# An early crossbar DMA transpose of the bf16 identity into the first FFN transpose buffer, issued at the head of the sync queue's attention work

A Trainium2 kernel in raw Bass, reviewed for correctness before it was run.

## The reference

~~~python
import numpy as np
import jax
import jax.numpy as jnp
def _softmax(x, axis=-1):
    return jax.nn.softmax(x, axis=axis)
def _gelu(x):
    return jax.nn.gelu(x, approximate=True)
def _silu(x):
    return jax.nn.silu(x)
def _sigmoid(x):
    return jax.nn.sigmoid(x)
def _layernorm(x, axis=-1, eps=1e-05):
    m = jnp.mean(x, axis=axis, keepdims=True)
    v = jnp.var(x, axis=axis, keepdims=True)
    return (x - m) / jnp.sqrt(v + eps)
def _scatter_add(tgt, idx, src, axis=0):
    return tgt.at[idx].add(src)
def _segment_sum(src, seg, n):
    return jax.ops.segment_sum(src, seg, n)
kernel_name = 'mk_xattn_ffn_d1_seqx_r4_0b0915'
def setup_inputs(seed: int=0):
    np.random.seed(seed)
    _w = jnp.asarray
    def _rec_inputs():
        import jax
        import jax.numpy as jnp
        _rk = jax.random.key(seed)
        x = -0.0002928 + 1 * jax.random.normal(jax.random.fold_in(_rk, 1), (16, 128, 256), jnp.float32)
        _lenS = 128 - jax.random.randint(jax.random.fold_in(_rk, 7), (16,), 0, max(1, 128 // 4) + 1, jnp.int32)
        _lenS2 = 128 - jax.random.randint(jax.random.fold_in(_rk, 8), (16,), 0, max(1, 128 // 4) + 1, jnp.int32)
        _ctx_1024P = jax.random.normal(jax.random.fold_in(_rk, 11), (16, 16, 256), jnp.float32)
        _ctx_1024c = jax.random.dirichlet(jax.random.fold_in(_rk, 511), 0.3 * jnp.ones((16,), jnp.float32), (16, 128))
        _ctx_1024t = jnp.einsum('bsk,bkd->bsd', _ctx_1024c, _ctx_1024P)
        _ctx_1024t = _ctx_1024t * jax.lax.rsqrt(jnp.mean(jnp.square(_ctx_1024t)) + 1e-12) * 0.953939
        ctx_1024 = -1.39393e-06 + 0.999914 * (_ctx_1024t + 0.3 * jax.random.normal(jax.random.fold_in(_rk, 611), (16, 128, 256), jnp.float32))
        return (x, ctx_1024)
    x, ctx_1024 = _rec_inputs()
    def _L0_xattn_setup():
        import jax, jax.numpy as jnp
        import numpy as np
        N_HEADS = 16
        EMBED = 256
        HEAD_DIM = EMBED // N_HEADS
        key = jax.random.key(seed)
        ks = jax.random.split(key, 11)
        B, S, E = (2, 512, EMBED)
        s = 1.0 / np.sqrt(E)
        return {'q': jax.random.normal(ks[0], (B, S, E), jnp.float32), 'k': jax.random.normal(ks[1], (B, S, E), jnp.float32), 'v': jax.random.normal(ks[2], (B, S, E), jnp.float32), 'Wq': jax.random.normal(ks[3], (E, E), jnp.float32) * s, 'bq': jax.random.normal(ks[4], (E,), jnp.float32) * s, 'Wk': jax.random.normal(ks[5], (E, E), jnp.float32) * s, 'bk': jax.random.normal(ks[6], (E,), jnp.float32) * s, 'Wv': jax.random.normal(ks[7], (E, E), jnp.float32) * s, 'bv': jax.random.normal(ks[8], (E,), jnp.float32) * s, 'Wp': jax.random.normal(ks[9], (E, E), jnp.float32) * s, 'bp': jax.random.normal(ks[10], (E,), jnp.float32) * s}
    _L0_xattn_all = _L0_xattn_setup()
    _L0_xattn_in = {k: v for k, v in _L0_xattn_all.items() if k in ('Wq', 'bq', 'Wk', 'bk', 'Wv', 'bv', 'Wp', 'bp')}
    del _L0_xattn_all
    def _L0_ffn_setup():
        import jax, jax.numpy as jnp
        import numpy as np
        B, S, N_EMBD = (4, 1024, 256)
        HIDDEN = 4 * N_EMBD
        M_BITS_FC = 3
        M_BITS_PROJ = 3
        BLOCK_K = 32
        def block_quant(v, m_bits, bk):
            *lead, K = v.shape
            vb = v.reshape(*lead, K // bk, bk)
            amax = jnp.max(jnp.abs(vb), axis=-1, keepdims=True)
            tiny = jnp.asarray(2.0 ** (-126), v.dtype)
            e = jnp.floor(jnp.log2(jnp.maximum(amax, tiny)))
            scale = jnp.exp2(e - m_bits)
            q = jnp.round(vb / scale) * scale
            q = vb + jax.lax.stop_gradient(q - vb)
            return q.reshape(v.shape)
        def lowprec_linear(x, w, b, m_bits, bk):
            xq = block_quant(x, m_bits, bk)
            wq = block_quant(w, m_bits, bk)
            return jnp.einsum('bsk,nk->bsn', xq, wq) + b
        key = jax.random.key(seed)
        k0, k1, k2 = jax.random.split(key, 3)
        x = jax.random.normal(k0, (B, S, N_EMBD), jnp.float32)
        w_fc = jax.random.normal(k1, (HIDDEN, N_EMBD), jnp.float32) * (1.0 / np.sqrt(N_EMBD))
        b_fc = jnp.zeros((HIDDEN,), jnp.float32)
        w_proj = jax.random.normal(k2, (N_EMBD, HIDDEN), jnp.float32) * (1.0 / np.sqrt(HIDDEN))
        b_proj = jnp.zeros((N_EMBD,), jnp.float32)
        return {'x': x, 'w_fc': w_fc, 'b_fc': b_fc, 'w_proj': w_proj, 'b_proj': b_proj}
    _L0_ffn_all = _L0_ffn_setup()
    _L0_ffn_in = {k: v for k, v in _L0_ffn_all.items() if k in ('w_fc', 'b_fc', 'w_proj', 'b_proj')}
    del _L0_ffn_all
    return {'x': x, 'ctx_1024': ctx_1024, 'L0_xattn_Wq': _L0_xattn_in['Wq'], 'L0_xattn_bq': _L0_xattn_in['bq'], 'L0_xattn_Wk': _L0_xattn_in['Wk'], 'L0_xattn_bk': _L0_xattn_in['bk'], 'L0_xattn_Wv': _L0_xattn_in['Wv'], 'L0_xattn_bv': _L0_xattn_in['bv'], 'L0_xattn_Wp': _L0_xattn_in['Wp'], 'L0_xattn_bp': _L0_xattn_in['bp'], 'L0_ffn_w_fc': _L0_ffn_in['w_fc'], 'L0_ffn_b_fc': _L0_ffn_in['b_fc'], 'L0_ffn_w_proj': _L0_ffn_in['w_proj'], 'L0_ffn_b_proj': _L0_ffn_in['b_proj']}
def reference(x, ctx_1024, L0_xattn_Wq, L0_xattn_bq, L0_xattn_Wk, L0_xattn_bk, L0_xattn_Wv, L0_xattn_bv, L0_xattn_Wp, L0_xattn_bp, L0_ffn_w_fc, L0_ffn_b_fc, L0_ffn_w_proj, L0_ffn_b_proj):
    import jax
    import jax.numpy as jnp
    def _L0_xattn_ref(q, k, v, Wq, bq, Wk, bk, Wv, bv, Wp, bp):
        import jax, jax.numpy as jnp
        import numpy as np
        N_HEADS = 16
        EMBED = 256
        HEAD_DIM = EMBED // N_HEADS
        B, Sq, E = q.shape
        Skv = k.shape[1]
        qh = q @ Wq.T + bq
        kh = k @ Wk.T + bk
        vh = v @ Wv.T + bv
        qh = qh.reshape(B, N_HEADS, Sq, HEAD_DIM)
        kh = kh.reshape(B, N_HEADS, Skv, HEAD_DIM)
        vh = vh.reshape(B, N_HEADS, Skv, HEAD_DIM)
        scale = 1.0 / jnp.sqrt(jnp.float32(HEAD_DIM))
        scores = jnp.einsum('bhqd,bhkd->bhqk', qh, kh) * scale
        causal = jnp.triu(jnp.ones((Sq, Sq), bool), k=1)
        scores = jnp.where(causal, -jnp.inf, scores)
        attn = jax.nn.softmax(scores, axis=-1)
        out = jnp.einsum('bhqk,bhkd->bhqd', attn, vh)
        out = out.reshape(B, Sq, E)
        return out @ Wp.T + bp
    def _L0_ffn_ref(x, w_fc, b_fc, w_proj, b_proj):
        import jax, jax.numpy as jnp
        import numpy as np
        B, S, N_EMBD = (4, 1024, 256)
        HIDDEN = 4 * N_EMBD
        M_BITS_FC = 3
        M_BITS_PROJ = 3
        BLOCK_K = 32
        def block_quant(v, m_bits, bk):
            *lead, K = v.shape
            vb = v.reshape(*lead, K // bk, bk)
            amax = jnp.max(jnp.abs(vb), axis=-1, keepdims=True)
            tiny = jnp.asarray(2.0 ** (-126), v.dtype)
            e = jnp.floor(jnp.log2(jnp.maximum(amax, tiny)))
            scale = jnp.exp2(e - m_bits)
            q = jnp.round(vb / scale) * scale
            q = vb + jax.lax.stop_gradient(q - vb)
            return q.reshape(v.shape)
        def lowprec_linear(x, w, b, m_bits, bk):
            xq = block_quant(x, m_bits, bk)
            wq = block_quant(w, m_bits, bk)
            return jnp.einsum('bsk,nk->bsn', xq, wq) + b
        h = lowprec_linear(x, w_fc, b_fc, M_BITS_FC, BLOCK_K)
        h = jax.nn.gelu(h, approximate=False)
        return lowprec_linear(h, w_proj, b_proj, M_BITS_PROJ, BLOCK_K)
    x = x + _L0_xattn_ref(_layernorm(x, axis=-1), ctx_1024, ctx_1024, L0_xattn_Wq, L0_xattn_bq, L0_xattn_Wk, L0_xattn_bk, L0_xattn_Wv, L0_xattn_bv, L0_xattn_Wp, L0_xattn_bp)
    x = x + _L0_ffn_ref(_layernorm(x, axis=-1), L0_ffn_w_fc, L0_ffn_b_fc, L0_ffn_w_proj, L0_ffn_b_proj)
    return x
_drawn_inputs = setup_inputs
def setup_inputs(seed=0):
    import zlib
    import numpy as np
    out = dict(_drawn_inputs(seed))
    spreads = {'L0_ffn_b_fc': (0.0, 0.1), 'L0_ffn_b_proj': (0.0, 0.1)}
    factors = {}
    for name, (base, spread) in spreads.items():
        noise = np.random.default_rng([zlib.crc32(name.encode()), seed]).standard_normal(out[name].shape)
        drawn = base * np.exp(spread * noise) if base else spread * noise
        out[name] = jnp.asarray(drawn.astype(out[name].dtype))
    for name, factor in factors.items():
        out[name] = (out[name] * factor).astype(out[name].dtype)
    return out
~~~

## The kernel before

This version passed the check below.

Parts that the change does not touch are left out, as marked.

~~~python
from contextlib import ExitStack
import concourse.bass as bass
from concourse import mybir
B, S, E = 16, 128, 256
NH, HD = 16, 16
HID, BLK, MBITS = 1024, 32, 3
P = 128
RPH = S // NH
NJ = E // HD
NPAIR = B // 2
PT = 2 * S
KC = E // P
EPS = 1e-5
BIG = 1e30
SCALE = HD ** -0.5
TINY = 2.0 ** -126
MAGIC = 1.5 * 2.0 ** (23 - MBITS)
NG, NM = 4, 4
NW = 4
def build_program(nc, x, ctx, Wq, bq, Wk, bk, Wv, bv, Wp, bp, w_fc, b_fc, w_proj, b_proj, out):
    f32, bf16, i32 = mybir.dt.float32, mybir.dt.bfloat16, mybir.dt.int32
    ALU, ACT, AX = mybir.AluOpType, mybir.ActivationFunctionType, mybir.AxisListType
    x_v = x.rearrange("b s e -> s b e")
    ctx_v = ctx.rearrange("b s e -> s b e")
    out_v = out.rearrange("b s e -> s b e")
    es = ExitStack()
    with es:
        def sb(name, shape, dt=f32):
            return es.enter_context(nc.sbuf_tensor(name, shape, dt))
        def sem(name):
            return es.enter_context(nc.semaphore(name))
        ident_f = sb("ident_f", [P, P])
        ident_b = sb("ident_b", [P, P], bf16)
        ones_b = sb("ones_b", [65, P], bf16)
        mask_q = sb("mask_q", [P, 2, P], bf16)
        col_i = sb("col_i", [P, P], i32)
        col_f = sb("col_f", [P, P])
        colt_i = sb("colt_i", [P, P], i32)
        colt_f = sb("colt_f", [P, P])
        row_i = sb("row_i", [P, 1], i32)
        row_lo = sb("row_lo", [P, 1], i32)
        row_hi = sb("row_hi", [P, 1], i32)
        row_f = sb("row_f", [P, 1])
        rlo_f = sb("rlo_f", [P, 1])
        rhi_f = sb("rhi_f", [P, 1])
        rowt_f = sb("rowt_f", [P, 1])
        neg_half = sb("neg_half", [P, 2])
        tick = sb("tick", [P, 1])
        wT = sb("wT", [P, 3, KC, KC, P])
        wpT = sb("wpT", [P, KC, E])
        bias = sb("bias", [P, 3, KC])
        bias_q = sb("bias_q", [P, KC])
        BP, BF, BO, BN = 0, E, E + HID, 2 * E + HID
        b_rows = sb("b_rows", [BN // P, P])
        b_rest = sb("b_rest", [BN // P, P])
        b_part = [sb(f"b_part{n}", [BN // P, P], bf16) for n in range(3)]
        bpart = sb("bpart", [65, BN], bf16)
        fc_rows = sb("fc_rows", [P, HID // P, E])
        pj_rows = sb("pj_rows", [P, KC, HID])
        fc_q = sb("fc_q", [P, HID // P, E], bf16)
        pj_q = sb("pj_q", [P, KC, HID], bf16)
        wfcT = sb("wfcT", [P, KC, HID], bf16)
        wpjT = sb("wpjT", [P, HID // P, E], bf16)
        w_amax = sb("w_amax", [P, HID * KC // BLK // 4])
        w_exp = sb("w_exp", [P, HID * KC // BLK // 4])
        w_mag = [sb(f"w_mag{n}", [P, HID * KC // BLK]) for n in range(2)]
        X = sb("X", [P, B, E])
        XQ = sb("XQ", [P, B, E], bf16)
        cbuf = [sb(f"cbuf{n}", [P, 2, E]) for n in range(2)]
        st1 = sb("st1", [P, 2, 6])
        mv1 = sb("mv1", [P, 2, 2])
        ve1 = sb("ve1", [P, 2])
        rs1 = sb("rs1", [P, 2])
        xn = sb("xn", [P, 2, E])
        xnT = sb("xnT", [P, KC, PT])
        cT = sb("cT", [P, KC, PT])
        full = [sb(f"full{t}", [P, KC * PT]) for t in range(3)]
        QS = [sb(f"QS{n}", [P, NJ // KC * P]) for n in range(2)]
        KS = [sb(f"KS{n}", [P, NJ // KC * P]) for n in range(2)]
        QC = [sb(f"QC{n}", [P, 2 * NM, P]) for n in range(2)]
        VS = [sb(f"VS{n}", [P, NJ // KC * P // 2]) for n in range(2)]
        w_rows = sb("w_rows", [P, 3, KC, E])
        wp_rows = sb("wp_rows", [P, KC, E])
        wp_perm = sb("wp_perm", [P, KC, KC, P])
        V1 = [sb(f"V1{n}", [P, NM, NG, 2, 2 * HD]) for n in range(2)]
        negm = sb("negm", [P, 4, 2, 2])
        prob = sb("prob", [P, 4, 2, 2, P])
        probT = sb("probT", [P, 4, 2, 2, P])
        oT = sb("oT", [P, NJ, 2, 4, RPH])
        oden = [sb(f"oden{n}", [P, NG, KC, 2, P // NG]) for n in range(2)]
        lden = sb("lden", [P, KC * 2 * P])
        rden = sb("rden", [P, KC * 2 * P])
        den1 = sb("den1", [P, 2 * PT // NG // NM])
        rden1 = sb("rden1", [P, 2 * PT // NG // NM])
        off1 = lden
        off2 = sb("off2", [P, KC * 2 * P])
        nout = sb("nout", [P, KC * 2 * P])
        onrm = sb("onrm", [P, KC, 2, P])
        st2 = sb("st2", [P, 2, 6])
        mv2 = sb("mv2", [P, 2, 2])
        ve2 = sb("ve2", [P, 2])
        rs2 = sb("rs2", [P, 2])
        xn2 = sb("xn2", [P, 2, E])
        xr2 = sb("xr2", [P, 2, E])
        x_amax = sb("x_amax", [P, 2 * E // BLK])
        x_exp = sb("x_exp", [P, 2 * E // BLK])
        x_mag = sb("x_mag", [P, 2 * E // BLK])
        xqT = [sb(f"xqT{n}", [P, KC, P], bf16) for n in range(2)]
        hrn = [sb(f"hrn{n}", [P, HID]) for n in range(2)]
        hq = [sb(f"hq{n}", [P, HID], bf16) for n in range(2)]
        h_amax = sb("h_amax", [P, HID // BLK])
        h_exp = sb("h_exp", [P, HID // BLK])
        h_mag = [sb(f"h_mag{n}", [P, HID // BLK]) for n in range(2)]
        hqT = [sb(f"hqT{n}", [P, HID // P, P], bf16) for n in range(2)]
        res = [m[:, 0:E] for m in full[0:2]]
        s_banks = es.enter_context(nc.psum_tensor("s_banks", [P, NG, 512], f32))
        bank = [s_banks[:, n, :] for n in range(NG)]
        bank += [es.enter_context(nc.psum_tensor(f"bank{n}", [P, 512], f32)) for n in range(4, 8)]
        t_bank, work0, work1, out_b = bank[4:8]
        down_b, exp_b = bank[6], bank[7]
        names = """x0_in x1_in x_in c0_in c1_in wq_in wk_in wv_in wp_in bias_in brow_in fc_in pj_in
            iota v1_set qs_set warm perm_set row_cast col_cast row_bits wT_in wT_out wp_permuted b_parts b_moved ones_set
            bpart_set bn1 ag1 eps1 pow1 xn_ready tx_done tx_copied tc_done tc_copied
            proj_done proj_copied q_stacked k_stacked v_stacked q_apart bias_scaled
            s_done max_done exp_done pt_done pt_copied av_done v_done v_copied
            o_copied o_moved den_moved rden_out rden_moved lden_done rden_done newton onrm_done y_done y_copied
            bn2 ag2 eps2 pow2 xn2_done amax2 exp2 mag2 round2 xq_done
            w_amax_done w_exp_done w_mag_done w_round fc_ready wtr_done wtr_copied
            tq_done tq_copied f1_done gelu_done h_amax_done h_exp_done h_mag_done h_round hq_done
            th_done th_copied f2_done f2_copied res_done last_res stored0 stored1""".split()
        sm = {n: sem(n) for n in names}
        def quant_exp(eng, dst, src):
            return eng.tensor_scalar(dst.bitcast(i32), src.bitcast(i32), 0x7F800000, None, ALU.bitwise_and)
        def quant_mag(eng, dst, src):
            return eng.tensor_scalar(dst, src, TINY, MAGIC, ALU.max, ALU.mult)
        LAST_OUT = 5
        def hid_b(par):
            return s_banks[:, 2 * par:2 * par + 2, :]
        def apart():
            nc.vector.memset(tick[:, :], 0.0)
        def blocks(ap):
            return ap.rearrange("p (k b) -> p k b", b=BLK)
        def spread(ap, n):
            return ap.unsqueeze(2).to_broadcast([P, n, BLK])
        def v_heads(m):
            return slice(m, m + NM * (P - 1) + 1, NM)
        def y_bank(p):
            return out_b if p == NPAIR - 1 else work1 if p > NPAIR - 4 else work0
        def c_bank(p):
            return out_b if p == 0 else work1
        def x_bank(p):
            return t_bank if p == 0 else work1
        def proj_bank(p, t):
            return work0 if p else (work0, work1, out_b)[t]
        def half_bank(n):
            return bank[5 - n]
        def weight_bank(n):
            return work1 if n == 1 else work0
        def q_bank(t):
            return work0[:, t * P:(t + 1) * P] if t < 2 else t_bank[:, 0:P]
        def pt_bank(k):
            return t_bank
        block = es.enter_context(nc.Block())
        scratch = nc.dram_tensor("rden_scratch", (NG * 8 * P,), f32, kind="Internal").ap()
        def steps(eng, step):
            for i in range(NPAIR):
                step(i, i % 2, i == 0, i == NPAIR - 1)
        def ahead(i):
            return type(i) is not int or i < NPAIR - 2
        def tiles(eng, tile):
            for t in range(B):
                tile(t, t % 2, t == 0, t == B - 1)
        @block.sync
        def _(sp):
            for t, (W, arrived) in enumerate(((Wk, sm["wk_in"]), (Wq, sm["wq_in"]), (Wv, sm["wv_in"]))):
                for c in range(KC):
                    sp.dma_start(w_rows[:, t, c, :],
                                 W.rearrange("(j c d) e -> c d j e", c=KC, d=HD)[c]).then_inc(arrived, 16)
            with nc.allow_non_contiguous_dma(reason="biases, one element per partition"):
                for t, bb in enumerate((bk, bq, bv)):
                    for c in range(KC):
                        sp.dma_start(bias[:, t, c:c + 1],
                                     bb.rearrange("(j c d o) -> c d j o", c=KC, d=HD, o=1)[c]).then_inc(sm["bias_in"], 16)
            sp.dma_start(wp_rows[:, :, :], Wp.rearrange("(a p) e -> p a e", p=P)).then_inc(sm["wp_in"], 16)
            for bb, at, w in ((bp, BP, E), (b_fc, BF, HID), (b_proj, BO, E)):
                sp.dma_start(b_rows[at // P:(at + w) // P, :], bb.rearrange("(r n) -> r n", n=P)).then_inc(sm["brow_in"], 16)
            def stack_rows(p, par, t):
                to, arrived = ((KS, sm["k_stacked"]), (QS, sm["q_stacked"]))[t]
                sp.wait_ge(sm["proj_copied"], 3 * p + t + 1)
                for g in range(NG):
                    if p or t == 0 or g == NG - 1:
                        sp.dma_start(to[par][32 * g:32 * g + HD, :], full[t][:, g * P:(g + 1) * P])\
                          .then_inc(arrived, 16)
            def stack_values(p, par):
                sp.wait_ge(sm["proj_copied"], 3 * p + 3)
                for n in range(2 * NG):
                    sp.dma_start(VS[par][HD * n:HD * n + HD, :], full[2][:, n * 64:(n + 1) * 64])\
                      .then_inc(sm["v_stacked"], 16)
            def load_ctx(p, par):
                sp.wait_ge(sm["tc_done"], p + 1)
                sp.dma_start(cbuf[par][:, :, :], ctx_v[:, bass.ds(2 * p + 4, 2), :]).then_inc(sm[f"c{par}_in"], 16)
            stack_rows(0, 0, 0)
            sp.wait_ge(sm["qs_set"], 2)
            stack_rows(0, 0, 1)
            stack_values(0, 0)
            sp.dma_start(fc_rows[:, :, :], w_fc.rearrange("(a p) e -> p a e", p=P)).then_inc(sm["fc_in"], 16)
            load_ctx(0, 0)
            load_ctx(1, 1)
            sp.wait_ge(sm["bpart_set"], 1)
            sp.wait_ge(sm["b_parts"], 4)
            for n in range(3):
                sp.dma_start(bpart[32 * n:32 * n + 1, :], b_part[n][:, :]).then_inc(sm["b_moved"], 16)
            def move_out(p):
                sp.wait_ge(sm["o_copied"], 2 * p + 2)
                if p:
                    sp.wait_ge(sm["onrm_done"], p)
                for g in range(NG):
                    for n in range(2):
                        lo = 32 * g + HD * n
                        sp.dma_start(oden[n][:, g, :, :, :].rearrange("p c b x -> p (c b x)"),
                                     oT[lo:lo + HD, :, :, :, :].rearrange("p j b k r -> p (j b k r)"))\
                          .then_inc(sm["o_moved"], 16)
            def move_last():
                sp.wait_ge(sm["o_copied"], 2 * NPAIR)
                sp.wait_ge(sm["onrm_done"], NPAIR - 1)
                for g in range(NG):
                    sp.dma_start(den1[32 * g:32 * g + 32, :],
                                 oT[32 * g + HD:32 * g + HD + 1, :, :, :, :].rearrange("p j b k r -> p (j b k r)"))\
                      .then_inc(sm["den_moved"], 16)
                for g in range(NG):
                    sp.dma_start(oden[0][:, g, :, :, :].rearrange("p c b x -> p (c b x)"),
                                 oT[32 * g:32 * g + HD, :, :, :, :].rearrange("p j b k r -> p (j b k r)"))\
                      .then_inc(sm["o_moved"], 16)
                sp.wait_ge(sm["newton"], 3 * NPAIR - 2)
                sp.dma_start(scratch.rearrange("(p c) -> p c", c=32), rden1[:, :]).then_inc(sm["rden_out"], 16)
                sp.wait_ge(sm["rden_out"], 16)
                for g in range(NG):
                    sp.dma_start(rden[:, g * P:(g + 1) * P],
                                 scratch[g * 8 * P:(g + 1) * 8 * P].unsqueeze(0).to_broadcast([HD, 8 * P]))\
                      .then_inc(sm["rden_moved"], 16)
            def step(i, par, first, last):
                if not last:
                    if not first:
                        sp.wait_ge(sm["s_done"], NW * i)
                    stack_rows(i + 1, 1 - par, 0)
                if not first:
                    move_out(i - 1)
                if not last:
                    if not first:
                        sp.wait_ge(sm["q_apart"], i)
                    stack_rows(i + 1, 1 - par, 1)
                    if not first:
                        sp.wait_ge(sm["v_done"], i)
                    stack_values(i + 1, 1 - par)
                if first:
                    sp.dma_start(pj_rows[:, :, :], w_proj.rearrange("(a p) e -> p a e", p=P))\
                      .then_inc(sm["pj_in"], 16)
                if i < NPAIR - 4:
                    load_ctx(i + 2, par)
            for i in range(NPAIR):
                step(i, i % 2, i == 0, i == NPAIR - 1)
            move_last()
            def tile(t, par, first, last):
                if t < B - 2:
                    sp.wait_ge(sm["res_done"], t + 1)
                else:
                    sp.wait_ge(sm["last_res"], t - B + 3)
                sp.dma_start(out_v[:, bass.ds(t, 1), :], res[par]).then_inc(sm[f"stored{par}"], 16)
            tiles(sp, tile)
            for par in range(2):
                sp.wait_ge(sm[f"stored{par}"], 8 * B)
        @block.scalar
        def _(act):
            act.dma_start(X[:, 0:2, :], x_v[:, 0:2, :]).then_inc(sm["x0_in"], 16)
            act.dma_start(cbuf[0][:, :, :], ctx_v[:, 0:2, :]).then_inc(sm["c0_in"], 16)
            act.dma_start(X[:, 2:4, :], x_v[:, 2:4, :]).then_inc(sm["x1_in"], 16)
            act.dma_start(cbuf[1][:, :, :], ctx_v[:, 2:4, :]).then_inc(sm["c1_in"], 16)
            def copy_proj(p, t):
                act.wait_ge(sm["proj_done"], 3 * p + t + 1)
                if type(p) is not int or p:
                    stacked, n_dma = ((sm["k_stacked"], NG), (sm["q_stacked"], NG), (sm["v_stacked"], 2 * NG))[t]
                    act.wait_ge(stacked, 16 * n_dma * p)
                for c in range(KC):
                    src = proj_bank(p, t)[:, c * PT:(c + 1) * PT]
                    if t < 2:
                        ins = nc.scalar.activation(
                            full[t][:, :].rearrange("p (g n c r) -> p c g n r", g=NG, n=2 * NM, c=KC)[:, c],
                            src.rearrange("p (g n r) -> p g n r", g=NG, n=2 * NM), ACT.Identity,
                            bias=(bias_q[:, c:c + 1] if t else bias[:, t, c:c + 1]), scale=(SCALE if t else 1.0))
                    else:
                        for b in range(2):
                            ins = nc.scalar.activation(
                                full[t][:, :].rearrange("p (g b c r m) -> p b c g r m", g=NG, b=2, c=KC,
                                                        r=RPH)[:, b, c],
                                src.rearrange("p (g b m r) -> p b g r m", g=NG, r=RPH, b=2)[:, b],
                                ACT.Identity, bias=bias[:, t, c:c + 1])
                ins.then_inc(sm["proj_copied"], 1)
            def copy_tx(p):
                act.wait_ge(sm["tx_done"], p + 1)
                if p:
                    act.wait_ge(sm["proj_done"], 3 * p - 1)
                nc.scalar.copy(xnT[:, :, :].rearrange("p k t -> p (k t)"), x_bank(p)[:, :]).then_inc(sm["tx_copied"], 1)
            def copy_tc(p):
                act.wait_ge(sm["tc_done"], p + 1)
                if p:
                    act.wait_ge(sm["proj_done"], 3 * p)
                nc.scalar.copy(cT[:, :, :].rearrange("p k t -> p (k t)"), c_bank(p)[:, :]).then_inc(sm["tc_copied"], 1)
            def copy_v(i, par):
                act.wait_ge(sm["v_done"], i + 1)
                if i > 1:
                    act.wait_ge(sm["av_done"], NW * (i - 1))
                nc.scalar.copy(V1[par][:, :, :, :, 0:HD].rearrange("p m g b d -> p (m g b) d"),
                              work1[:, :].rearrange("p (h d) -> p h d", d=HD)).then_inc(sm["v_copied"], 1)
            nc.scalar.preload_act_table_set("natural_log_exp_and_others")
            def copy_wT(n):
                act.wait_ge(sm["wT_in"], n + 1)
                nc.scalar.copy(wT[:, n, :, :, :].rearrange("p k c m -> p (k c m)"), bank[n][:, :])\
                    .then_inc(sm["wT_out"], 1)
            copy_tc(0)
            copy_wT(0)
            copy_wT(1)
            copy_tx(0)
            act.dma_start(X[:, 4:B, :], x_v[:, 4:B, :]).then_inc(sm["x_in"], 16)
            act.wait_ge(sm["bias_in"], 16 * 6)
            copy_proj(0, 0)
            copy_wT(2)
            act.wait_ge(sm["bias_scaled"], 1)
            copy_proj(0, 1)
            act.wait_ge(sm["proj_copied"], 2)
            act.wait_ge(sm["qs_set"], 1)
            for g in range(NG - 1):
                act.dma_start(QS[0][32 * g:32 * g + HD, :], full[1][:, g * P:(g + 1) * P]).then_inc(sm["q_stacked"], 16)
            copy_proj(0, 2)
            copy_tc(1)
            def exps(k):
                act.wait_ge(sm["max_done"], k + 1)
                if k >= 4:
                    act.wait_ge(sm["pt_done"], k - 3)
                for u in range(2):
                    for s in range(2):
                        ins = nc.scalar.activation(prob[:, k % 4, u, s, :],
                                                   s_banks[:, 2 * (k % 2) + u, s * P:(s + 1) * P],
                                                   ACT.Exp, bias=negm[:, k % 4, u, s:s + 1])
                ins.then_inc(sm["exp_done"], 1)
            def invert(p):
                act.wait_ge(sm["o_moved"], 128 * p + 128)
                if p:
                    act.wait_ge(sm["onrm_done"], p)
                nc.scalar.activation(lden[:, :], oden[1][:, :, :, :, :].rearrange("p g c b t -> p (g c b t)"),
                                     ACT.Ln).then_inc(sm["lden_done"], 1)
                act.wait_ge(sm["lden_done"], p + 1)
                nc.scalar.activation(rden[:, :], lden[:, :], ACT.Exp, scale=-1.0).then_inc(sm["rden_done"], 1)
            def copy_tq(t, par):
                act.wait_ge(sm["tq_done"], t + 1)
                if t == 0:
                    act.wait_ge(sm["tq_done"], 2)
                if t >= 2:
                    act.wait_ge(sm["f1_done"], 2 * t - 2)
                nc.scalar.copy(xqT[par][:, :, :].rearrange("p k t -> p (k t)"),
                              q_bank(t).bitcast(bf16)).then_inc(sm["tq_copied"], 1)
            def copy_weights(n):
                act.wait_ge(sm["wtr_done"], n + 1)
                dst = wfcT if n < 2 else wpjT
                d = dst[:, :, :].rearrange("p a e -> p (a e)")[:, (n % 2) * HID:(n % 2 + 1) * HID]
                nc.scalar.copy(d, weight_bank(n)[:, :].bitcast(bf16)).then_inc(sm["wtr_copied"], 1)
            def copy_out(i, b):
                act.wait_ge(sm["av_done"], NW * i + 2 * b + 2)
                if b == 0:
                    act.wait_ge(sm["o_moved"], 128 * i)
                nc.scalar.copy(oT[:, :, b, :, :],
                               out_b[:, :].rearrange("p (k j r) -> p j k r", j=NJ, r=RPH))\
                    .then_inc(sm["o_copied"], 1)
            def step(i, par, first, last):
                k = 2 * NW * i
                exps(k)
                exps(k + 1)
                if not last:
                    copy_tx(i + 1)
                    copy_proj(i + 1, 0)
                else:
                    copy_weights(0)
                    copy_weights(1)
                if not first:
                    copy_out(i - 1, 1)
                exps(k + 2)
                exps(k + 3)
                copy_v(i, par)
                if not last:
                    copy_proj(i + 1, 1)
                else:
                    copy_weights(2)
                exps(k + 4)
                exps(k + 5)
                if not last:
                    copy_proj(i + 1, 2)
                else:
                    copy_weights(3)
                    invert(i - 1)
                exps(k + 6)
                exps(k + 7)
                copy_out(i, 0)
                if ahead(i):
# ... lines 403 to 417 left out
            def copy_th(t, par):
                act.wait_ge(sm["th_done"], t + 1)
                if t >= 2:
                    act.wait_ge(sm["f2_done"], t - 1)
                nc.scalar.copy(hqT[par][:, :, :].rearrange("p a t -> p (a t)"),
                               bank[5][:, :].bitcast(bf16)).then_inc(sm["th_copied"], 1)
            def tile(t, par, first, last):
# ... lines 425 to 438 left out
            for n in range(2):
                act.wait_ge(sm["th_done"], B + n)
                if n == 0:
                    act.wait_ge(sm["f2_done"], B - 2)
                nc.scalar.copy(hqT[1][:, 4 * n:4 * n + 4, :].rearrange("p a t -> p (a t)"),
                               half_bank(n)[:, 0:2 * P].bitcast(bf16)).then_inc(sm["th_copied"], 1)
        @block.gpsimd
        def _(pool):
            nc.gpsimd.iota(col_i[:, :], pattern=[[1, P]], base=0, channel_multiplier=0).then_inc(sm["iota"], 1)
            nc.gpsimd.iota(colt_i[:, :], pattern=[[1, NJ], [NJ, RPH]], base=0, channel_multiplier=0).then_inc(sm["iota"], 1)
            nc.gpsimd.iota(row_i[:, :], pattern=[[0, 1]], base=0, channel_multiplier=1).then_inc(sm["iota"], 1)
            nc.gpsimd.memset(neg_half[:, :], -0.5).then_inc(sm["ones_set"], 1)
            nc.gpsimd.memset(ones_b[:, :], 1.0).then_inc(sm["ones_set"], 1)
            def power1(p):
                pool.wait_ge(sm["eps1"], p + 1)
# ... lines 454 to 457 left out
            def round_rows(p):
                pool.wait_ge(sm["round2"], p + 1)
                nc.gpsimd.tensor_tensor(XQ[:, bass.ds(2 * p, 2), :].rearrange("p b (k c) -> p (b k) c", c=BLK),
                                        blocks(xr2[:, :, :].rearrange("p b e -> p (b e)")),
                                        spread(x_mag[:, :], 2 * E // BLK), ALU.subtract).then_inc(sm["xq_done"], 1)
            pool.wait_ge(sm["ones_set"], 1)
            power1(0)
            pool.wait_ge(sm["xn_ready"], 2)
# ... lines 466 to 559 left out
        def _(dve):
            V = nc.vector
# ... lines 562 to 600 left out
            norm1(0)
            V.tensor_scalar(ident_b[:, :], col_f[:, :], row_f[:, :], None, ALU.is_equal).then_inc(sm["ones_set"], 1)
            dve.wait_ge(sm["row_cast"], 4)
            for g in range(2):
                V.tensor_scalar(mask_q[:, g, :], colt_f[:, :], rowt_f[:, :], -BIG, ALU.is_gt, ALU.mult)\
                    .then_inc(sm["ones_set"], 1)
            dve.wait_ge(sm["bias_in"], 16 * 6)
            V.tensor_scalar(bias_q[:, :], bias[:, 1, :], SCALE, None, ALU.mult).then_inc(sm["bias_scaled"], 1)
# ... lines 609 to 703 left out
            EXPONENTS_AT = {(0, 3): 0, (1, 0): 1, (1, 1): 2, (1, 3): 3, (2, 1): 4, (2, 3): 5, (3, 3): 6, (4, 3): 7}
# ... lines 705 to 794 left out
        def _(pe):
            T = nc.tensor
# ... lines 797 to 829 left out
            def trans_w(n):
# ... lines 831 to 835 left out
                ins.then_inc(sm["wT_in"], 1)
            pe.wait_ge(sm["ones_set"], 2)
            def keep_busy(to, count):
                for n in range(count):
# ... lines 840 to 862 left out
            def scores(i, w, par):
# ... lines 864 to 868 left out
                for g in range(NG):
                    T.matmul(s_banks[:, g, 0:2 * P], ident_b[:, :], mask_q[:, :, :].rearrange("p s t -> p (s t)"),
                             start=True, stop=False)
                for s in range(2):
# ... lines 873 to 926 left out
            pe.wait_ge(sm["wT_out"], 4)
            pe.wait_ge(sm["ones_set"], 5)
            pe.wait_ge(sm["v1_set"], 2)
            def trans_q(t):
# ... lines 931 to 942 left out
                for k in range(KC):
                    ins = T.transpose(q_bank(t).bitcast(bf16)[:, k * P:(k + 1) * P],
                                      XQ[:, bass.ds(t, 1), P * k:P * k + P].rearrange("p o e -> p (o e)"),
                                      ident_b[:, :])
                ins.then_inc(sm["tq_done"], 1)
            def step(i, par, first, last):
# ... lines 949 to 987 left out
                if first:
                    pe.wait_ge(sm["b_moved"], 48)
                elif last:
                    trans_q(0)
# ... lines 992 to 994 left out
            def trans_weights(n):
# ... lines 996 to 1003 left out
                for a in range(8):
                    if n < 2:
                        src = fc_q[:, a, P * n:P * n + P]
                    else:
                        m, f = divmod(8 * (n - 2) + a, KC)
                        src = pj_q[:, f, P * m:P * m + P]
                    ins = T.transpose(dst[:, a, :], src, ident_b[:, :])
                ins.then_inc(sm["wtr_done"], 1)
            steps(pe, step)
# ... lines 1013 to 1031 left out
            def trans_h(t, par):
# ... lines 1033 to 1038 left out
                for a in range(HID // P):
                    ins = T.transpose(dst[:, a, :], hq[par][:, a * P:(a + 1) * P], ident_b[:, :])
                ins.then_inc(sm["th_done"], 1)
            def ffn_down(t, par):
# ... lines 1043 to 1049 left out
                for a in range(HID // P):
                    ins = T.matmul(o, hqT[par][:, a, :], wpjT[:, a, :], start=False, stop=(a == HID // P - 1))
                ins.then_inc(sm["f2_done"], 1)
            def tile(t, par, first, last):
# ... lines 1054 to 1066 left out
            def half_of_last(n):
# ... lines 1068 to 1071 left out
                for a in range(4):
                    ins = T.transpose(dst[:, a, :], hq[1][:, (4 * n + a) * P:(4 * n + a + 1) * P], ident_b[:, :])
                ins.then_inc(sm["th_done"], 1)
            half_of_last(0)
# ... lines 1076 to 1079 left out
            for a in range(HID // P):
                if a % 4 == 0:
                    pe.wait_ge(sm["th_copied"], B + a // 4)
                ins = T.matmul(down_b[:, 0:E], hqT[1][:, a, :], wpjT[:, a, :], start=False, stop=(a == HID // P - 1))
            ins.then_inc(sm["f2_done"], 1)
_INS = ['x', 'ctx_1024', 'L0_xattn_Wq', 'L0_xattn_bq', 'L0_xattn_Wk', 'L0_xattn_bk', 'L0_xattn_Wv', 'L0_xattn_bv',
        'L0_xattn_Wp', 'L0_xattn_bp', 'L0_ffn_w_fc', 'L0_ffn_b_fc', 'L0_ffn_w_proj', 'L0_ffn_b_proj']
def kernel(**inputs):
# ... lines 1088 to 1093 left out
    for name in _INS:
        a = np.ascontiguousarray(inputs[name])
        arrays[f"in_{name}"] = a
        args.append(nc.dram_tensor(f"in_{name}", a.shape, mb.dt.from_np(a.dtype), kind="ExternalInput").ap())
    args.append(nc.dram_tensor("out_0", (B, S, E), mb.dt.float32, kind="ExternalOutput").ap())
# ... lines 1099 to 1102 left out
~~~

## The change

Once the bf16 identity is built, the sync engine issues one 128x128 DMA transpose of `ident_b` into slot 0 of `hqT[0]`, before the first pair's K, Q and V rows are stacked. The buffer is idle until the FFN phase, where `copy_th` overwrites it, so the transfer should not disturb any result. The wait `ones_set >= 3` holds the transpose until `ident_b` exists. Its completion is counted on `b_moved`, next to the bias-row moves that the tensor engine already waits for.

~~~diff
--- before.py
+++ after.py
@@ -198,8 +198,10 @@
                       .then_inc(sm["v_stacked"], 16)
             def load_ctx(p, par):
                 sp.wait_ge(sm["tc_done"], p + 1)
                 sp.dma_start(cbuf[par][:, :, :], ctx_v[:, bass.ds(2 * p + 4, 2), :]).then_inc(sm[f"c{par}_in"], 16)
+            sp.wait_ge(sm["ones_set"], 3)
+            sp.dma_start_transpose(hqT[0][:,0,:],ident_b[:,:]).then_inc(sm["b_moved"],16)
             stack_rows(0, 0, 0)
             sp.wait_ge(sm["qs_set"], 2)
             stack_rows(0, 0, 1)
             stack_values(0, 0)
~~~

## The check

The check is the build for the chip, then a run in the instruction-level simulator with its race detector on. The run must end, and the outputs must be finite and agree with the reference within bounds. The ways it can end:

A. it passes
B. a data race: two accesses to the same memory (SBUF, PSUM or DRAM) that nothing orders, a PSUM bank conflict among them
C. a semaphore race: a wait that different increments can meet, or an increment or clear that is not ordered with a wait and can change what the wait sees
D. deadlock or hang: instructions wait on each other for ever, whether the build finds the cycle, the simulator stops, or the run times out
E. NaN or inf turns up in an output or on the way
F. wrong values: finite, but they differ from the reference by more than the check allows
G. a read of memory that was never written or still holds another tile's data, or an access out of bounds
H. the build refuses the kernel: no space, an operand or instruction that the hardware rules do not allow, or a check of the builder such as low-precision accumulation
I. the chip stops the program with an error

## The review, before the run

**`b_moved` counts (highest risk).** Before the change, `b_moved` had exactly three increments of 16, one from each `sp.dma_start(bpart[32 * n:32 * n + 1, :], b_part[n][:, :])`. Its only visible wait is the tensor engine's `pe.wait_ge(sm["b_moved"], 48)` in the first step. Three times 16 is 48, so the wait meant that all three rows had landed.

The transpose adds a fourth 16, making 64 in total, and the wait stays at 48. Any 48 of the 64 now release it. The transpose plus rows 0 and 1 is enough, with row 2 still in flight. By the count alone, all three rows with the transpose unfinished is enough too.

**Does anything order the transpose before the bias moves?** No visible wait on the sync queue looks at `b_moved`. Between the transpose and the `bpart` DMAs, SP waits on `proj_copied`, `qs_set`, `tc_done`, `bpart_set` and `b_parts`. None of these follows from the transpose's completion. Issue order on SP does not help: the Trainium skill's page on DMA states that completion is not FIFO per issuing engine, and that two in-flight DMAs sharing a semaphore can fill each other's count.

That page also says that a DMA's engines increment one by one. The sum of 48 can therefore be a mixture in which no particular `bpart` row is complete.

**What hangs on that wait.** After it, the tensor engine may use the `bpart` rows for the FFN bias terms. `bpart_set` suggests the buffer is filled beforehand, so an early read would find old finite contents. It would also overlap a DMA write. A timing in which all 64 have landed before the tensor engine arrives gives right values, but the count still proves nothing. A detector that follows increments sees a wait at 48 over mutually unordered increments.

**`hqT[0]` (second risk).** The transpose writes `hqT[0][:,0,:]`, and ACT's `copy_th(0)` later writes all of `hqT[0]`. The transpose's own completion signal is `b_moved`, whose wait no longer proves it done. This write-after-write has no sound chain through `b_moved` either, although in time they are far apart. Nothing reads the transposed identity before `copy_th` replaces it.

**`ones_set >= 3`: safe.** Pool adds 2 (`neg_half`, `ones_b`). DVE then adds `ident_b` and the two halves of `mask_q`, for a total of 5, which agrees with the tensor engine's later wait for 5. Pool alone reaches only 2, and `ident_b` is the first DVE increment, so 3 implies `ident_b` is written. DVE reaches it after `norm1(0)`, which needs Pool's `power1(0)`, queued behind both memsets.

**Deadlock: none found.** `ident_b` depends on `x0_in`, issued at the head of the ACT queue, and on Pool's power. The attention weights, biases and `b_rows` are issued on SP before the new wait. SP is merely delayed before `stack_rows(0, 0, 0)`. The extra increment can only release the `b_moved` wait earlier.

**Operand legality: looks fine.** Both sides are [128, 128] bf16 in SBUF, with no cast. The issuer is SP, a hardware-DGE queue, and the partition count is a multiple of 16. The call's exact builder rules and the 32-byte alignment of the allocations are not visible, so a small chance of refusal stays. No other transposing DMA appears in the code shown, so there is no clash of transpose streams.

**Space and numerics: unchanged.** No new tensor or semaphore is allocated. `ident_b` is not rewritten in the code shown, and `hqT[0]` is fully rewritten before FFN use.

**Least trust:** `.then_inc(sm["b_moved"],16)` on the transpose against `pe.wait_ge(sm["b_moved"], 48)`. The ambiguous wait precedes any read of `bpart`, so a semaphore report should come before a data-race report.

A 5%, B 14%, C 71%, D 2%, E 1%, F 2%, G 1%, H 3%, I 1%

Forecast: C.

## The result

The version failed with a semaphore race.

~~~text
SemaphoreRace: PE (I-2637) waits for semaphore $125 b_moved >= 48, which can be met by SP (I-94) (incremented it to 32), SP (I-95) (incremented it to 48) and also by SP (I-95) (incremented it to 48), SP (I-96) (incremented it to 64): on hardware the wait may pass after either.
~~~

## The repair

A later version passed the same check. Against the failing version:

~~~diff
--- before.py
+++ after.py
@@ -194,19 +194,19 @@
             def stack_values(p, par):
                 sp.wait_ge(sm["proj_copied"], 3 * p + 3)
                 for n in range(2 * NG):
                     sp.dma_start(VS[par][HD * n:HD * n + HD, :], full[2][:, n * 64:(n + 1) * 64])\
                       .then_inc(sm["v_stacked"], 16)
             def load_ctx(p, par):
                 sp.wait_ge(sm["tc_done"], p + 1)
                 sp.dma_start(cbuf[par][:, :, :], ctx_v[:, bass.ds(2 * p + 4, 2), :]).then_inc(sm[f"c{par}_in"], 16)
             sp.wait_ge(sm["ones_set"], 3)
-            sp.dma_start_transpose(hqT[0][:,0,:],ident_b[:,:]).then_inc(sm["b_moved"],16)
+            sp.dma_start_transpose(hqT[0][:,0,:],ident_b[:,:]).then_inc(sm["warm"],16)
             stack_rows(0, 0, 0)
             sp.wait_ge(sm["qs_set"], 2)
             stack_rows(0, 0, 1)
             stack_values(0, 0)
             sp.dma_start(fc_rows[:, :, :], w_fc.rearrange("(a p) e -> p a e", p=P)).then_inc(sm["fc_in"], 16)
             load_ctx(0, 0)
             load_ctx(1, 1)
             sp.wait_ge(sm["bpart_set"], 1)
             sp.wait_ge(sm["b_parts"], 4)
~~~

## Why

**The fault.** The new line `sp.dma_start_transpose(hqT[0][:,0,:],ident_b[:,:]).then_inc(sm["b_moved"],16)` adds a fourth increment to a semaphore that was sized for three. In the loop `for n in range(3):`, each `sp.dma_start(bpart[32 * n:32 * n + 1, :], b_part[n][:, :])` also adds 16 to `b_moved`. The wait `pe.wait_ge(sm["b_moved"], 48)` was left as it stood.

Before the change the total was 3 × 16 = 48, so reaching 48 needed every row. After it the total is 64 and the wait asks for 48. Sixteen of the 64 counts can now be missing when the wait passes, and they may be counts of the bias rows.

**How the message comes about.** The tool names I-94 taking the count to 32, I-95 to 48 and I-96 to 64. Some increment must already have taken it to 16. Three consecutive numbers fit the three `bpart` DMAs, which are issued with nothing between them. The transpose is issued much earlier on the same queue, with many DMAs in between, so it fits the first 16. This mapping is read from the code order; the message does not print it.

Starting from 16, the wait needs 32 more, and any two of the three rows supply that. The tool gives two such sets: I-94 with I-95 (rows 0 and 1), and I-95 with I-96 (rows 1 and 2). In the first, row 2 may still be on its way; the second leaves out row 0's increment. Being issued in order on one engine does not decide which row lands first. The DMA page of the Trainium skill says completion is not FIFO per issuing engine.

**The repair.** One line changes: the completion goes to `sm["warm"]` instead of `sm["b_moved"]`. That leaves `b_moved` with three increments against a wait of 48, so only the complete set can meet it. This cures the ambiguity rather than hiding it, because the wait again means that all three rows have landed.

The repaired version keeps `sp.wait_ge(sm["ones_set"], 3)`, the operands and the destination. It passed, so in that run the wait did not hang, the transpose was accepted, and its values did no harm.

**What is not settled.** The uses of `warm` lie in lines left out. It cannot be said whether any wait on `warm` orders the transpose's write of `hqT[0]` before ACT's `copy_th` overwrites the same buffer. The check reported nothing there after the repair.

Raising the tensor engine's wait to 64 would also make the set of increments unique. It would in addition put the transpose before all that the tensor engine does afterwards, including the `th_done` that `copy_th` waits for. Not run.

## On a chip

The wait may pass while one or more `bpart` rows are still landing. This rests on the skill's DMA page, which reports stale data on trn2 when two DMAs in flight share a semaphore. How soon after the wait `bpart` is read is not shown, and no chip run is shown.

## The review in hindsight

The review was right. The deciding step was the count: "The transpose adds a fourth 16, making 64 in total, and the wait stays at 48." It then found no wait on the sync queue that separates the transpose from the row moves. Its example of the transpose plus rows 0 and 1 matches the first set in the tool's message, under the mapping above. It also expected a semaphore report before a data-race report, and that is what came; its ground, that the wait precedes any read of `bpart`, cannot be checked in the printed lines.

One of its examples, all three rows with the transpose unfinished, is not spelled out in the message. Its second risk, the write-after-write on `hqT[0]`, stays unconfirmed: the repaired version still writes that buffer by the transpose and passed, and the use of `warm` is not visible.

## What to carry to other kernels

When a DMA is added to a kernel with hand-written semaphores, total every increment of the semaphore it uses and compare the sum with each wait on it. If the sum exceeds the wait and nothing orders the extra increment, the wait no longer says which transfers have landed. Give the new transfer a completion count that no existing wait relies on, and then check separately what orders its destination against later writers. Issue order on one queue does not stand in for the completion of an earlier DMA's write.
